# A change to a kernel

A Trainium2 kernel in raw Bass. Each change is traced through the code before it is run; then its result is given, and at the end why.

## The inputs

From the reference program:

~~~python
kernel_name = 'mk_vit_tower_postln_d2_tok_img512_r4_1fc5e0'
~~~

The reference program's inputs, by name, type and shape:

~~~text
x: float32 [32, 3, 96, 96]
L0_tok_W_main: float32 [64, 768]
L0_tok_b_main: float32 [64]
L0_tok_W_sx: float32 [16, 768]
L0_tok_b_sx: float32 [16]
L0_tok_W_sy: float32 [16, 768]
L0_tok_b_sy: float32 [16]
L0_tok_ln_g: float32 [128]
L0_tok_ln_b: float32 [128]
L0_attn_ke_w1: float32 [128, 128]
L0_attn_ke_b1: float32 [128]
L0_attn_ke_w2: float32 [128, 64]
L0_attn_ke_b2: float32 [64]
L0_attn_qe_w1: float32 [128, 128]
L0_attn_qe_b1: float32 [128]
L0_attn_qe_w2: float32 [128, 64]
L0_attn_qe_b2: float32 [64]
L0_attn_amp_w: float32 [128, 64]
L0_attn_amp_b: float32 [64]
L0_attn_v_w: float32 [128, 128]
L0_attn_v_b: float32 [128]
L0_attn_ln_g: float32 [128]
L0_attn_ln_b: float32 [128]
L0_attn_out_w: float32 [128, 128]
L0_attn_out_b: float32 [128]
L0_ffn_gamma: float32 [128]
L0_ffn_beta: float32 [128]
L0_ffn_Wd: float32 [64, 128, 128]
L0_ffn_spline_bases: float32 [64, 128, 16]
L0_ffn_spline_slopes: float32 [64, 128, 16]
L0_ffn_Wu: float32 [64, 128, 128]
L0_ffn_scale: float32 [64]
L1_attn_W_qkvb: float32 [1544, 128]
L1_attn_W_o: float32 [128, 512]
L1_attn_ln_g: float32 [128]
L1_attn_ln_b: float32 [128]
L1_ffn_gate_w: float32 [8, 128]
L1_ffn_w1: float32 [8, 512, 128]
L1_ffn_w2: float32 [8, 128, 512]
L1_ffn_w3: float32 [8, 512, 128]
L1_ffn_sw1: float32 [512, 128]
L1_ffn_sw2: float32 [128, 512]
~~~

## The kernel

This version passes the check below. Parts that the changes do not touch are left out, as marked.

~~~python
from contextlib import ExitStack
import concourse.bass as bass
from concourse import mybir
from concourse.alu_op_type import AluOpType as ALU
F32 = mybir.dt.float32
BF16 = mybir.dt.bfloat16
I32 = mybir.dt.int32
U8 = mybir.dt.uint8
ACT = mybir.ActivationFunctionType
X = mybir.AxisListType.X
D = 128
NIMG, NPATCH = 32, 36
TI = 11
PI = 3 * NPATCH
NI = TI * PI
NT = 9
N = NT * 128
# ... lines 18 to 23 left out
NH, HD = 8, 64
TURNS = 3 * HD + 1
INNER = 512
NOV = NT - 1
GRP = 4
# ... lines 29 to 35 stand in the diff
COLS = ["tok_bias", "ke_b1", "qe_b1", "ke_b2", "qe_b2", "amp_b", "ln_g", "ln_b", "gamma", "beta"]
def places():
    at, o = {}, 0
    for n, w in CONST:
# ... lines 40 to 42 left out
CAT, NCONST = places()
def vit_kernel(nc, A, out, stop=99, dbg=None):
    with ExitStack() as ctx:
        def sb(name, shape, dt=F32):
            return ctx.enter_context(nc.sbuf_tensor(name, shape, dt))
        cst = sb("cst", [128, NCONST])
        C = {n: cst[:, a:b] for n, (a, b) in CAT.items()}
# ... lines 50 to 59 left out
        regW = sb("regW", [128, 2 * E0 * 128])
        wd, wu = regW[:, 0:E0 * 128], regW[:, E0 * 128:]
        W1 = E1 * INNER
        w1, w3, w2 = regW[:, 0:W1], regW[:, W1:2 * W1], regW[:, 2 * W1:3 * W1]
# ... lines 64 to 67 left out
        w_heads = regW[:, 4608:4608 + 2 * NH * TURNS].rearrange("p (s x) -> p s x", x=TURNS)
        vbw = sb("vbw", [128, 512 + NH])
# ... lines 70 to 72 left out
        ball = sb("ball", [128, 4 * NI + 2 * (N + 128)])
        B = [ball[:, i * NI:(i + 1) * NI] for i in range(4)]
        B += [ball[:, 4 * NI + i * (N + 128):4 * NI + (i + 1) * (N + 128)] for i in range(2)]
# ... lines 76 to 90 left out
        key = sb("key", [128, NT, E0])
# ... lines 92 to 94 left out
        rk = sb("rk", [128, NT, E0])
# ... lines 96 to 108 left out
        def by_head(t):
            return t.rearrange("p (h e) -> p h e", h=NH)
        featT = regA[:, 0:6 * 2 * 12 * 65].rearrange("p (r s c x) -> p r s c x", r=6, s=2, x=65)
        xT = regW[:, 8192:8192 + N]
# ... lines 113 to 132 stand in the diff
        sg = regA[:, 4608:5632].rearrange("p (u i) -> p u i", u=2)
        gg = regA[:, 5632:6656].rearrange("p (u i) -> p u i", u=2)
        ov1 = regW[:, 13312:16384].rearrange("p (u w i) -> p u w i", u=2, w=3)
# ... lines 136 to 141 left out
        unperm = [regW[:, k * N:(k + 1) * N] for k in range(4)] + [fifth[:]]
        unperm += [B[i][:, 0:N] for i in (1, 2, 0, 5)]
        ps = ctx.enter_context(nc.psum_tensor("ps", [128, 4096], F32))
        def bank(b, n=512, p=128):
            return ps[0:p, b * 512:b * 512 + n]
        S = {}
# ... lines 148 to 153 left out
             "retr_ready", "h1_ready", "z1_ready", "tab_rest", "y_final", "sig_ready", "key_ps")
        sems("parts_high", "parts_rest", "parts_mid", "parts_low", "oh_ready", "rank_ps", "cnt_ready", "start_ps", "route_cols", "rows_ps", "pair_cols", "late_ps", "slots_ready", "pairs_ps", "pairs_ready",
             "perm_made", "perm_used", "unperm_made", "unsort_ps", "unsort_used", "tile_var", "tile_rstd", "hb_ready", "twice_ready", "sorted_ready", "win_ps", "upper_ps", "win_copied", "upper_copied", "upper_ready", "merged", "u_ready", "cell_ready", "first_cells", "ov0_ready", "yT_ps",
# ... lines 157 to 163 stand in the diff
        block = ctx.enter_context(nc.Block())
        count = {}
# ... lines 166 to 178 left out
        def done(eng, ins, name):
            post(ins, name)
            eng.wait_ge(S[name], count[name])
# ... lines 182 to 195 left out
            return job_bank(n)
        def job_bank(n):
# ... lines 198 to 205 stand in the diff
        UNITS = []
        for g in range(3):
            if g:
                UNITS += [("sum", g - 1, 1)]
            for h in range(NH):
# ... lines 211 to 213 left out
                if h == 4:
                    UNITS += [("sum", g, 0)]
# ... lines 216 to 225 stand in the diff
        NORM = {bk: NT + n + 1 for n, bk in enumerate(NORMS)}
        ACT_HALVES = {3: (0, 1), 4: (0, 1), 5: (0, 1), 6: (1,), 7: (1,), 8: (1,)}
# ... lines 228 to 234 left out
        def upto(eng, name, n):
            if n > 0:
                eng.wait_ge(S[name], n)
# ... lines 238 to 241 left out
        def _(sp):
            def load(dst, src, name):
                sp.dma_start(dst, src).then_inc(S[name], 16)
# ... lines 245 to 256 left out
            load(scale_row[:], A["scale"].partition_broadcast(128), "in_const")
# ... lines 258 to 262 left out
            sp.wait_ge(S["tok_ps"], 6)
            load(tab[0:E0, :], A["tab"], "in_tab")
            load(tab[E0:128, :], A["tab"], "in_tab")
            if stop > 3:
                for dst, n in ((sw1, "sw1"), (sw2, "sw2")):
                    load(dst, A[n], "in_ffn")
                sp.wait_ge(S["win_copied"], (HG + LG) * GRP)
# ... lines 270 to 278 stand in the diff
            if stop < 5:
                for n, v in (("in_wd", 16), ("in_wu", 16), ("in_att", 16), ("in_tab", 32), ("in_qkv", 48)):
                    sp.wait_ge(S[n], v)
            if stop == 1:
                sp.wait_ge(S["h0_ready"], 3)
                sp.dma_start(dbg[0:PI, :], HA[0:PI, :, :].rearrange("p a b -> p (a b)")).then_inc(S["stored"], 16)
            elif stop == 2:
                wait_used(sp, JOB["h1B", 2])
                sp.dma_start(dbg[:, 0:N], HB[:, 0:NT, :].rearrange("p a b -> p (a b)")).then_inc(S["stored"], 16)
            elif stop == 3:
                sp.wait_ge(S["h2_ready"], NT)
                sp.dma_start(dbg[:, 0:N], HA[:, 0:NT, :].rearrange("p a b -> p (a b)")).then_inc(S["stored"], 16)
            elif stop == 4:
                sp.wait_ge(S["h3_ready"], NT)
                sp.dma_start(dbg[:, 0:N], HB[:, 0:NT, :].rearrange("p a b -> p (a b)")).then_inc(S["stored"], 16)
            else:
                sp.wait_ge(S["y_final"], NT)
                sp.dma_start(out, HA[:, 0:NT, :]).then_inc(S["stored"], 16)
            sp.wait_ge(S["stored"], 16)
        @block.tensor
        def _(pe):
            I = C["ident"]
# ... lines 301 to 308 left out
            def job(what, g):
# ... lines 310 to 313 left out
                elif n >= 6:
                    pe.wait_ge(S["tok_used"], 3)
                elif n >= 2:
                    pe.wait_ge(S["tok_used"], 2)
                return job_bank(n)
            def tiles_T(what, g, src, p, groups, w):
                a, b = groups[g]
                o = job(what, g)
                for t in range(a, b):
                    last = nc.tensor.transpose(ps[:, o + (t - a) * w:o + (t - a) * w + w], src[0:p, t, :], I[0:p, 0:p])
# ... lines 324 to 438 left out
            def position_rows(o):
                for j in range(NT):
                    last = nc.tensor.matmul(ps[:, o + j * 128:o + (j + 1) * 128], pos[:, j:j + 1].to_broadcast([128, 128]),
                                            I, start=True, stop=True)
# ... lines 443 to 473 left out
                        nc.tensor.matmul(ps[0:NOV, o:o + E], late.to_broadcast([E, NOV]), C["triI"][0:E, 0:E], start=True, stop=True)
# ... lines 475 to 580 left out
            def tokens_T(g):
# ... lines 582 to 585 left out
                for t in range(a, b):
                    o = XT_BANK[g] * 512 + (t - a) * 128
                    last = nc.tensor.transpose(ps[:, o:o + 128], HA[:, t, :], I)
                post(last, "xT_ps")
# ... lines 590 to 594 left out
            def next_unit(*what):
                n = UNIT[what]
                assert n == count.get("unit_ps", 0)
                upto(pe, "unit_used", n - 1)
                return n
            def project_features(g, h, side):
                a, b = GROUPS[g]
                n = next_unit(SIDE[side], g, h)
                if h == 0 and side == 0:
                    pe.wait_ge(S["xT_done"], g + 1)
                w = w_heads[:, side * NH + h, :]
# ... lines 606 to 608 left out
            def gram(g, h):
                k = g * NH + h
# ... lines 611 to 614 left out
                upto(pe, "gram_used", k)
# ... lines 616 to 624 left out
            def query_sums(g, half):
                n = next_unit("sum", g, half)
                pe.wait_ge(S["unit_used"], UNIT["q", g, 4 * half + 3] + 1)
                for s_ in range(2):
                    for i in range(4):
                        f = featT[:, (g * NH + 4 * half + i) % 6, s_]
                        last = nc.tensor.matmul(unit_at(n, 0, 384)[32 * i:32 * i + 32, :].rearrange("p (c t) -> p c t", t=32),
                                                f[:, 0, 32:33].to_broadcast([128, 32]), f[:, :, 33:65], start=(s_ == 0), stop=(s_ == 1))
                post(last, "unit_ps")
            def query_sums_T(g, half):
                n = UNIT["sum", g, half]
                pe.wait_ge(S["sums_copied"], 2 * g + half + 1)
                for t in range(3):
                    last = nc.tensor.transpose(unit_at(n, 1)[:, t * 128:(t + 1) * 128], sumsT[:, t * 128:(t + 1) * 128], I)
                last.then_inc(S["sums_ps"], 1)
            def values(g, half):
                n = next_unit("v", g, half)
# ... lines 642 to 663 stand in the diff
                g = GROUP[b]
                pe.wait_ge(S["delta_done"], b + 1)
                pe.wait_ge(S["scores_ready"], g + 1)
                if b == 0:
                    pe.wait_ge(S["beta_done"], 1)
                elif b < 4:
                    pe.wait_ge(S["ot_done"], b)
# ... lines 671 to 676 stand in the diff
                    o = O_BANK[b][h // 4] * 512 + h % 4 * 65
                    for p in BLOCKS:
                        last = nc.tensor.matmul(ps[p, o:o + 65], causal[g % 2][p, (b - GROUPS[g][0]) * NH + h, :],
                                                delta[PLACE[b]][p, h, :], start=True, stop=True)
                    if h % 4 == 3:
                        last.then_inc(S["o_ps"], 1)
            def outputs_T(b):
                pe.wait_ge(S["o_done"], 2 * (b + 1) - scaled_by_act(b))
                upto(pe, "o_scaled", scaled_by_act(b))
                for i in range(4):
                    o = O_BANK[b][0] * 512 + i * 128
                    last = nc.tensor.transpose(ps[:, o:o + 128], outs[PLACE[b]][:, i * 128:(i + 1) * 128], I)
                last.then_inc(S["ot_ps"], 1)
            def project(b):
                o = O_BANK[b][1] * 512
                pe.wait_ge(S["ot_done"], b + 1)
                nc.tensor.matmul(ps[:, o:o + 128], I, HA[:, b, :], start=True, stop=False)
                for i in range(4):
                    last = nc.tensor.matmul(ps[:, o:o + 128], outT[PLACE[b]][:, i * 128:(i + 1) * 128],
# ... lines 696 to 698 left out
            def ffn_tokens_T(n):
                a, b = FIRST6[n]
                pe.wait_ge(S["h3_ready"], b)
                for t in range(a, b):
                    last = nc.tensor.transpose(ps[:, 2560 + (t - a) * 128:2560 + (t - a + 1) * 128], HB[:, t, :], I)
# ... lines 704 to 713 left out
            def shared_up(count_):
                for _ in range(count_):
# ... lines 716 to 722 left out
                        pe.wait_ge(S["sh_early_done"], 1 if n == 9 else 2)
                    o = shared_bank(n) * 512
# ... lines 725 to 740 stand in the diff
                    if g and h == 0:
                        query_sums(g - 1, 1)
                    project_features(g, h, 0)
                    if g and h == 0:
                        gram(g - 1, NH - 1)
# ... lines 746 to 751 left out
                    if g == 0 and h == 2:
                        pe.wait_ge(S["xT_done"], 3)
                        for t in range(NT):
                            last = mm(XT_BANK[1] * 512 + t * NH, xT[:, t * 128:(t + 1) * 128], w_beta, NH)
# ... lines 756 to 769 left out
                    if g == 0 and h == 1:
                        tokens_T(2)
# ... lines 772 to 786 stand in the diff
            project(3)
            outputs_T(4)
# ... lines 789 to 798 stand in the diff
            project(6)
            outputs_T(7)
            project(7)
            outputs_T(8)
# ... lines 803 to 866 left out
        def _(act):
# ... lines 868 to 917 left out
            nc.scalar.activation(tab_hi, tab, ACT.Copy).then_inc(S["tab_high"], 1)
# ... lines 919 to 932 left out
            for g, (a, b) in enumerate(TILES9):
                o = wait_full(act, "z1T", g)
                post(nc.scalar.activation(sgT[:, a * 128:b * 128], ps[:, o:o + (b - a) * 128], ACT.Sign,
                                          scale=Cc["gamma"], bias=Cc["beta"]), "job_act")
            def part_copies(r, src, between=lambda: None):
                act.wait_ge(S["z1_ready" if r == 0 else "h3_ready"], 3 if r == 0 else NT)
                flat = src[:, 0:NT, :].rearrange("p t d -> p (t d)")
                nc.scalar.activation(parts[0], flat, ACT.Copy).then_inc(S["parts_high"], 1)
                between()
                act.wait_ge(S["parts_rest"], r + 1)
                nc.scalar.activation(parts[1], rest, ACT.Copy).then_inc(S["parts_mid"], 1)
            part_copies(0, HA)
            for k in range(8):
# ... lines 946 to 948 left out
                nc.scalar.activation(tab_lo[:, c], tab[:, c], ACT.Copy).then_inc(S["tab_low"], 1)
# ... lines 950 to 952 left out
            def copy_windows(p):
                for g in range(HG + LG):
# ... lines 955 to 960 left out
                    for i in range(GRP):
                        o = (g % 2) * 512 + i * 128
                        ins = nc.scalar.activation(B[5][:, bass.ds(at[i], 128)], ps[:, o:o + 128], ACT.Copy)
                        done(act, ins, "win_copied")
            def rows_out(r):
                act.wait_ge(S["yT_ps"], r + 1)
                post(nc.scalar.activation(B[4][:, 0:N], ps[:, 1536:1536 + N], ACT.Copy), "accs_copied")
            act.wait_ge(S["perm_used"], NT)
            act.wait_ge(S["pairs_ready"], 1)
            post(nc.scalar.activation(B[4][:, 0:N].rearrange("p (g n) -> p g n", g=3),
                                      ps[:, 1536:3072].rearrange("p (g n) -> p g n", g=3)[:, :, 0:384], ACT.Identity,
                                      scale=Cc["gamma"], bias=Cc["beta"]), "sorted_ready")
            copy_windows(0)
            done(act, nc.scalar.activation(B[5][:, 0:N], B[5][:, 0:N], ACT.Sigmoid), "hn_ready")
            post(nc.scalar.activation(B[2][:, 0:N], B[5][:, 0:N], ACT.Copy, scale=float(GRID)), "u_ready")
            for c in range(3):
                act.wait_ge(S["tab_ps"], c + 1)
                o = c * 1024
                post(nc.scalar.activation(picked[:, :, c * 384:(c + 1) * 384],
                                          ps[:, o:o + 1024].rearrange("p (v n) -> p v n", v=2)[:, :, 0:384], ACT.Copy), "first_cells")
            act.wait_ge(S["cell_ready"], 1)
            for g in range(1, GRID):
                if g >= 3:
                    act.wait_ge(S["tab_used"], 3 * (g - 2))
                post(nc.scalar.activation(masks[:, g % 2, :], B[1][:, 0:N], ACT.Relu, bias=C["from_cell"][:, g:g + 1]), "mask_ready")
# ... lines 986 to 988 left out
            post(nc.scalar.activation(HB[:, 0:NT, :], HB[:, 0:NT, :], ACT.Copy, scale=2.0), "twice_ready")
            act.wait_ge(S["in_heads"], 16)
            for c in (slice(0, 2), slice(HD, HD + 1)):
                nc.scalar.activation(w_heads[:, :, c], w_heads[:, :, c], ACT.Copy, scale=-1.0).then_inc(S["edges_ready"], 1)
            if stop == 3:
                return
            def relu_parts(g, h, side):
                n, k = UNIT[SIDE[side], g, h], g * 2 * NH + 2 * h + side
# ... lines 997 to 1000 left out
                nc.scalar.activation(halves[:, k % 2, 1, :], unit_at(n, 0, 384), ACT.Relu, scale=-1.0).then_inc(S["relu_done"], 1)
            def copy_gram(g, h):
                k = g * NH + h
                act.wait_ge(S["gram_ps"], k + 1)
                if h == 0:
# ... lines 1006 to 1016 stand in the diff
                d = delta[PLACE[b]]
                nc.scalar.activation(d[:, :, 64], hscs[:, b, 1, :], ACT.Copy)
                nc.scalar.activation(d[:, :, 0:64], by_head(bank(E_BANK[b])), ACT.Copy).then_inc(S["delta_done"], 1)
            def scale_outputs(b):
                upto(act, "ot_ps", b if b < 4 else b - 2)
                for h in ACT_HALVES[b]:
                    act.wait_ge(S["o_recip"], scaled_by_act(b - 1) + ACT_HALVES[b].index(h) + 1)
                    for i in range(4):
                        o = O_BANK[b][h] * 512 + i * 65
                        last = nc.scalar.activation(by_head(outs[PLACE[b]])[:, 4 * h + i, :], ps[:, o:o + 64], ACT.Copy,
                                                    scale=hscs[:, b, 5, 4 * h + i:4 * h + i + 1])
                    last.then_inc(S["o_scaled"], 1)
            def outputs_T(b):
                act.wait_ge(S["ot_ps"], b + 1)
                upto(act, "y_ps", b if b < 4 else b - 2)
                nc.scalar.activation(outT[PLACE[b]], bank(O_BANK[b][0]), ACT.Copy).then_inc(S["ot_done"], 1)
            def tokens_T(g):
                a, b = GROUPS[g]
                act.wait_ge(S["xT_ps"], g + 1)
                post(nc.scalar.activation(xT[:, a * 128:b * 128], ps[:, XT_BANK[g] * 512:XT_BANK[g] * 512 + 384], ACT.Copy), "xT_done")
            def ffn_tokens_T(n):
                a, b = FIRST6[n]
                act.wait_ge(S["h3T_ps"], n + 1)
                post(nc.scalar.activation(h3T[:, a * 128:b * 128], ps[:, 2560:2560 + (b - a) * 128], ACT.Copy), "h3T_ready")
# ... lines 1041 to 1046 left out
            for g in range(3):
                for h in range(NH):
                    if g and h == 0:
                        copy_sums(g - 1, 1)
# ... lines 1051 to 1056 stand in the diff
                        act.wait_ge(S["beta_ps"], 1)
                        nc.scalar.activation(beta[:], bank(XT_BANK[1], NT * NH).rearrange("p (t h) -> p t h", h=NH),
                                             ACT.Sigmoid).then_inc(S["beta_done"], 1)
# ... lines 1060 to 1062 left out
                    if h == 4:
                        copy_sums(g, 0)
                    if g == 0 and h == 1:
# ... lines 1066 to 1089 stand in the diff
            scale_outputs(7)
            outputs_T(6)
            scale_outputs(8)
            outputs_T(7)
            outputs_T(8)
# ... lines 1095 to 1098 left out
            def early_shared(n):
                a, b, o = ((0, 4, 3072), (4, 6, 3840))[n]
                act.wait_ge(S["sh_early_ps"], n + 1)
                post(nc.scalar.activation(sh_early[:, a * 128:b * 128], ps[:, o:o + (b - a) * 128], ACT.Copy), "sh_early_done")
# ... lines 1103 to 1108 left out
            post(nc.scalar.activation(B[4][:, 0:N].rearrange("p (g n) -> p g n", g=3),
                                      ps[:, 1536:3072].rearrange("p (g n) -> p g n", g=3)[:, :, 0:384], ACT.Copy), "sorted_ready")
# ... lines 1111 to 1118 left out
            def result(k):
# ... lines 1120 to 1124 left out
                post(nc.scalar.activation(B[5][:, bass.ds(starts[k % 4], 128)], ps[:, 2048 + (k % 2) * 512:2176 + (k % 2) * 512],
                                          ACT.Copy), "y1_copied")
            def late_down(k):
                if k == E1:
                    places[:] = late_weights(act, 0, NOV, (E1 - 1) * INNER)
                post(nc.scalar.activation(ov1[:, k % 2, 2, :], w2[:, bass.ds(places[k - E1], INNER)], ACT.Copy), "ov_down_ready")
# ... lines 1131 to 1141 left out
        def _(pool):
            done(pool, nc.gpsimd.memset(mhalf[:], -0.5), "pool_step")
# ... lines 1144 to 1174 left out
                for i in range(NT):
                    tile_inv_sqrt(n0 + i + 1, i)
            pool.wait_ge(S["accs_copied"], 1)
# ... lines 1178 to 1183 stand in the diff
                    nc.gpsimd.tensor_tensor(HA[:, b, :], HA[:, b, :], R["l1_b"], ALU.add).then_inc(S["hb_ready"], 1)
                tile_inv_sqrt(NORM[b, k], b)
# ... lines 1186 to 1192 left out
        def _(dve):
            def step(ins):
                done(dve, ins, "dve_step")
# ... lines 1196 to 1204 left out
            def norm_scaled(src, dst, p, a, b, n):
                dve.wait_ge(S["rstd_ready"], n)
                for i in range(a, b):
                    last = nc.vector.tensor_scalar(dst[0:p, i, :], src[0:p, i, :], mv[0:p, i, 0:1], rstd[0:p, i:i + 1],
                                                   ALU.subtract, ALU.mult)
# ... lines 1210 to 1214 left out
            def over_tiles(row, p, t):
                return row[0:p, :].unsqueeze(1).to_broadcast([p, t, 128])
            def shifted_channels(g):
                a, b = TILES4[g]
                dve.wait_ge(S["tok_own"], g + 1)
                own = B[1][:, a * PI:b * PI]
                far = ps[:, (2 * g + 1) * 512:(2 * g + 1) * 512 + (b - a) * PI]
                for q in range(4):
                    p = slice(32 * q, 32 * q + 16)
                    if q < 2:
                        x, y = own[p].rearrange("p (m j) -> p m j", j=6), far[p].rearrange("p (m j) -> p m j", j=6)
                    else:
                        x, y = own[p].rearrange("p (b i) -> p b i", i=36), far[p].rearrange("p (b i) -> p b i", i=36)
# ... lines 1228 to 1282 left out
            nc.vector.tensor_copy(trib[:], C["triS"]).then_inc(S["consts_made"], 1)
# ... lines 1284 to 1441 left out
            def unsort_and_norm(r, n0, name, between=lambda i: None):
                for i in range(NT):
                    dve.wait_ge(S["unsort_ps"], r * NT + i + 1)
# ... lines 1445 to 1481 left out
            for g in range(1, GRID):
                m = masks[:, g % 2, :]
                dve.wait_ge(S["mask_ready"], g)
                for c in range(3):
# ... lines 1486 to 1491 left out
                    post(nc.vector.copy_predicated(dst, m[:, c * 384:(c + 1) * 384].unsqueeze(1).to_broadcast([128, 2, 384]), src), "tab_used")
                    n += 1
            dve.wait_ge(S["tab_used"], n)
            step(nc.vector.tensor_tensor(lp, lp, picked[:, 1, :], ALU.mult))
            done(dve, nc.vector.tensor_tensor(lp, picked[:, 0, :], lp, ALU.subtract), "hs_ready")
# ... lines 1497 to 1499 left out
            def product(g, h, side, low):
                n, r = UNIT[SIDE[side], g, h], g * NH + h
# ... lines 1502 to 1507 left out
                ins = nc.vector.scalar_tensor_tensor(featT[:, r % 6, low, :, 0 if side else 33:32 if side else 65],
                                                     unit_at(n, 1, 384).rearrange("p (c t) -> p c t", t=32), 0.0,
                                                     halves[:, k % 2, low, :].rearrange("p (c t) -> p c t", t=32),
                                                     ALU.min if low else ALU.max, ALU.mult)
# ... lines 1512 to 1520 left out
            def own(ins):
                own_steps[0] += 1
                ins.then_inc(S["l1_step"], 1)
                dve.wait_ge(S["l1_step"], own_steps[0])
            def query_sums(g, half):
                n = UNIT["sum", g, half]
                a, b = GROUPS[g]
                dve.wait_ge(S["sums_ps"], 2 * g + half + 1)
                post(nc.vector.tensor_scalar(hscs[:, a:b, 3, 4 * half:4 * half + 4],
                                             unit_at(n, 1, 384).rearrange("p (t i x) -> p t i x", t=3, i=4)[:, :, :, 0], 8.0 * EPS, None,
                                             ALU.mult), "unit_used")
            def group_scales(g):
                a, b = GROUPS[g]
                dve.wait_ge(S["gram_used"], NH * (g + 1))
                own(nc.vector.reciprocal(hscs[:, a:b, 1, :], graw[g % 2][:, :, :, 32]))
                if g == 0:
                    dve.wait_ge(S["beta_done"], 1)
                own(nc.vector.tensor_tensor(hscs[:, a:b, 0, :], hscs[:, a:b, 1, :], beta[:, a:b, :], ALU.mult))
                own(nc.vector.tensor_tensor(hscs[:, a:b, 2, :], hscs[:, a:b, 1, :], hscs[:, a:b, 0, :], ALU.mult))
            def scaled_values(g, half):
                n = UNIT["v", g, half]
                dve.wait_ge(S["unit_ps"], n + 1)
                for i, t in enumerate(range(2 * half, min(2 * half + 2, 3))):
# ... lines 1544 to 1550 stand in the diff
                r = graw[g % 2]
                gk = gk4[:, 0:768].rearrange("p (t h x) -> p t h x", t=3, h=NH)
                own(nc.vector.tensor_tensor(gk, r[:, :, :, 0:32], hscs[:, a:b, 2, :].unsqueeze(3).to_broadcast([128, 3, NH, 32]), ALU.mult))
                gk = gk4[:, 0:768].rearrange("p (q x) -> p q x", x=32)
                own(nc.vector.tensor_tensor(gk, gk, C["maskU"].unsqueeze(1).to_broadcast([128, 24, 32]), ALU.mult))
            def causal_scores(g):
                if g >= 2:
                    dve.wait_ge(S["o_ps"], 2 * GROUPS[g - 2][1])
                nc.vector.tensor_tensor(causal[g % 2].rearrange("p (t h) x -> p t h x", t=3), graw[g % 2][:, :, :, 33:65],
                                        C["maskT"].unsqueeze(1).unsqueeze(1).to_broadcast([128, 3, NH, 32]),
                                        ALU.mult).then_inc(S["scores_ready"], 1)
            def to_lanes(g):
# ... lines 1563 to 1579 stand in the diff
                    dve.wait_ge(S["o_ps"], 2 * b + h + 1)
                    if h == 0:
                        upto(dve, "ot_ps", b if b < 4 else b - 2)
                    o = bank(O_BANK[b][h], 260).rearrange("p (h e) -> p h e", h=4)
                    hs_ = slice(4 * h, 4 * h + 4)
                    own(nc.vector.scalar_tensor_tensor(hsc[:, 4, hs_], o[:, :, 64], 8.0, hsc[:, 3, hs_], ALU.mult, ALU.add))
                    if h in ACT_HALVES.get(b, ()):
                        nc.vector.reciprocal(hsc[:, 5, hs_], hsc[:, 4, hs_]).then_inc(S["o_recip"], 1)
                        continue
                    own(nc.vector.reciprocal(hsc[:, 5, hs_], hsc[:, 4, hs_]))
                    nc.vector.tensor_tensor(by_head(outs[PLACE[b]])[:, hs_, :], o[:, :, 0:64],
                                            hsc[:, 5, hs_].unsqueeze(2).to_broadcast([128, 4, 64]), ALU.mult).then_inc(S["o_done"], 1)
            def add_projected(b):
                dve.wait_ge(S["y_ps"], b + 1)
                y = bank(O_BANK[b][1], 128)
# ... lines 1595 to 1597 left out
                done(dve, nc.vector.scalar_tensor_tensor(HB[:, b, :], y, mv[:, b, 0:1], R["l1_g"], ALU.subtract, ALU.mult), "y_done")
            def norm_affine(j):
                dve.wait_ge(S["tile_rstd"], NORM[j, 0])
                dve.wait_ge(S["hb_ready"], j + 1)
                own(nc.vector.scalar_tensor_tensor(HB[:, j, :], HB[:, j, :], rstd[:, j:j + 1], HA[:, j, :], ALU.mult, ALU.add))
                tile_stats(HB, j)
            def last_norm(b):
                post(tile_norm(HB, b, NORM[b, 1]), "h3_ready")
            own(nc.vector.memset(gk4[:], 0.0))
            for g in range(3):
                for i in range(2 * NH):
# ... lines 1609 to 1622 left out
                        decayed_gram(g - 1)
                    if g and i == 3:
                        to_lanes(g - 1)
# ... lines 1626 to 1665 stand in the diff
            norm_affine(3)
            add_projected(5)
            norm_affine(4)
            last_norm(3)
            norm_affine(5)
            outputs(6)
            last_norm(4)
            last_norm(5)
            outputs(7)
            outputs(8)
            add_projected(6)
            add_projected(7)
            norm_affine(6)
            add_projected(8)
            norm_affine(7)
            last_norm(6)
            norm_affine(8)
            last_norm(7)
            last_norm(8)
            dve.wait_ge(S["gate_ps"], 2)
            lg = key[:, :, 0:E1]
            step(nc.vector.tensor_copy(lg, ps[:, 3584:3584 + NT * E1].rearrange("p (t e) -> p t e", e=E1)))
            step(nc.vector.tensor_reduce(kmax[:], lg, X, ALU.max))
            done(dve, nc.vector.tensor_tensor(wtop[:], kmax[:], kmax[:], ALU.subtract), "top_ready")
            step(nc.vector.tensor_tensor(lg, lg, kmax[:].unsqueeze(2).to_broadcast([128, NT, E1]), ALU.is_equal))
            step(nc.vector.tensor_tensor(lg, lg, C["prefer"].unsqueeze(1).to_broadcast([128, NT, E1]), ALU.mult))
            step(nc.vector.tensor_reduce(kmax[:], lg, X, ALU.max))
            done(dve, nc.vector.tensor_tensor(oh[:, :, 0, 0:E1], lg, kmax[:].unsqueeze(2).to_broadcast([128, NT, E1]), ALU.is_equal), "oh_ready")
# ... lines 1694 to 1697 left out
            for k in range(E1 + NOV):
# ... lines 1699 to 1706 left out
                post(nc.vector.tensor_tensor(gg[:, k % 2, :], ps[:, (k % 2) * 1024 + 512:(k % 2) * 1024 + 1024], sg[:, k % 2, :],
                                             ALU.mult), "g_done")
# ... lines 1709 to 1711 left out
            step(nc.vector.tensor_tensor(scl[:], scl[:], wtop[:], ALU.mult))
# ... lines 1713 to 1716 left out
def pack(a):
# ... lines 1718 to 1751 left out
    o["scale"] = a["L0_ffn_scale"]
# ... lines 1753 to 1758 left out
    w = a["L1_attn_W_qkvb"].reshape(NH, 3 * HD + 1, 128)
    q = np.arange(HD)
    turns = np.concatenate([np.roll(q, 2), np.roll(q, 1), q[-1:], q])
    o["qkw"] = np.concatenate([w[:, i * HD + turns].reshape(NH * TURNS, 128) for i in range(2)], axis=0).T
    o["vbw"] = np.concatenate([w[:, 2 * HD:3 * HD].reshape(NH * HD, 128), w[:, 3 * HD]], axis=0).T
# ... lines 1764 to 1769 left out
    o["sw2"] = a["L1_ffn_sw2"].reshape(128, 4, 128).transpose(2, 1, 0).reshape(128, -1)
    c = {}
# ... lines 1772 to 1778 stand in the diff
    c["slot"] = np.broadcast_to(np.arange(N), (128, N))
    c["tile_end"] = np.broadcast_to(np.arange(1, 9) * 128, (128, 8))
# ... lines 1781 to 1792 left out
    o["consts"] = np.concatenate([np.asarray(c[n], f) for n, _ in CONST], axis=1)
# ... lines 1794 to 1805 left out
~~~

## The check

Each version is built for the chip and then run in the instruction-level simulator with its race detector on. The run must end, and the outputs must be finite and agree with the reference within bounds. A version can fail by a data race, a semaphore race, a deadlock, NaN or inf, wrong values, a read of memory that it has not written, or a refusal by the build. The simulator fills memory that was never written with NaN and refuses most reads of bytes that still belong to an earlier tile.

## Change 1, to the kernel above

~~~diff
--- before.py
+++ after.py
@@ -29,7 +29,7 @@
 TILES4 = [(0, 4), (4, 8), (8, 11)]
 FIRST_CHUNKS = [(0, 1), (1, 2), (2, 4), (4, 6)]
 TILES9 = [(0, 4), (4, 8), (8, 9)]
-CONST = [("ident", 128), ("maskimg", PI), ("maskU", 32), ("maskT", 32), ("triS", 128), ("triI", 128),
+CONST = [("ident", 128), ("maskimg", PI), ("maskU", 32), ("minus_first", 1), ("maskT", 32), ("triS", 128), ("triI", 128),
          ("slot", N), ("tile_end", 8), ("expert1", E0), ("invnorm", 1), ("sin_scale", 1), ("sin_bias", 1), ("kcol", 1), ("k128", 1),
          ("slotcol", NT), ("keybias", E0), ("prefer", E1), ("one", 1), ("from_cell", GRID)]
 ROWS = ["tok_g", "tok_b", "v_b", "out_b", "l1_g", "l1_b"]
@@ -113,20 +113,24 @@
         halves = regW[:, 9344:10880].rearrange("p (n s x) -> p n s x", n=2, s=2)
         graw = [regW[:, a:a + 1560].rearrange("p (t h x) -> p t h x", h=NH, x=65) for a in (10880, 12440)]
         solved = regW[:, 14000:15024]
-        inverse_T = solved.rearrange("p (q t) -> p q t", t=32)
+        lower_left = [regW[:, a:a + 768].rearrange("p (t h x) -> p t h x", h=NH, x=32) for a in (0, 768)]
+        firsts = [by_head(ball[:, a:a + 512]) for a in (3088, 3600)]
+        crossed = [by_head(ball[:, a:a + 512]) for a in (4112, 4624)]
+        inverse_T = ball[:, 5136:5904].rearrange("p (q t) -> p q t", t=32)
         causal = [ball[:, a:a + 768].rearrange("p (q t) -> p q t", t=32) for a in (0, 768)]
         sumsT = regW[:, 15536:15920]
         homes = [attw[:, 0:512], tokw[:, 1024:1536], sgT[:, 0:1024].bitcast(F32), ohs[:, 0:1024].bitcast(F32),
                  ball[:, 6144:6656], ball[:, 6656:7168]]
         rhs_v = [by_head(t) for t in homes]
-        gk4, lower = sb("gk4", [128, NH * 128]), sb("lower", [128, NH * 128])
+        gk4, lower = sb("gk4", [128, NH * 128]), sb("lower", [128, 2 * 528])
         ov_wd, ov_wu = gk4, lower
-        lower3 = lower.rearrange("p (s t) -> p s t", t=32)
+        lower3 = lower[:, 0:1024].rearrange("p (s t) -> p s t", t=32)
+        pair16 = lower.rearrange("p (c x) -> p c x", c=2)[:, :, 0:512].rearrange("p c (s t) -> p c s t", t=32)
         term = k64.rearrange("p a b -> p (a b)")
         PLACE = [0, 0, 0, 0, 1, 2, 0, 1, 2]
-        delta = [by_head(t) for t in (rk.rearrange("p a b -> p (a b)")[:, 0:NH * 65], regW[:, 12440:12960], regW[:, 12960:13480])]
+        delta = [by_head(t) for t in (rk.rearrange("p a b -> p (a b)")[:, 0:NH * 65], ball[:, 1536:2056], ball[:, 2056:2576])]
         outs = [regW[:, 15024:15536], regW[:, 9344:9856], regW[:, 9856:10368]]
-        outT = [key.rearrange("p a b -> p (a b)")[:, 0:512], regW[:, 10368:10880], regW[:, 13480:13992]]
+        outT = [key.rearrange("p a b -> p (a b)")[:, 0:512], regW[:, 10368:10880], ball[:, 2576:3088]]
         hscs = sb("hscs", [128, NT, 6, NH])
         beta = sb("beta", [128, NT, NH])
         gs = regA[:, 0:4 * N]
@@ -157,7 +161,7 @@
              "accs_copied", "hn_ready", "posrow_ready")
         sems("tab_split", "tab_high", "tab_low", "tab_ps", "tab_used", "mask_ready", "hs_ready", "h2_ready")
         sems("edges_ready", "unit_ps", "unit_used", "relu_done", "signs_set", "gram_ps", "gram_used", "sums_copied", "sums_ps", "beta_ps", "beta_done",
-             "xT_ps", "xT_done", "scores_ready", "solved", "e_ps", "delta_done",
+             "xT_ps", "xT_done", "scores_ready", "solved", "half_zero", "half_ready", "inverse_ready", "first_ps", "first_done", "cross_ps", "cross_done", "e_ps", "delta_done",
              "o_ps", "o_done", "o_recip", "o_scaled", "ot_ps", "ot_done", "y_ps", "y_done", "l1_step")
         sems("h3_ready", "h3T_ready", "gate_ps", "s1_ps", "s1_used", "sh_ps", "sh_early_ps", "sh_early_done", "sh_added", "up_ps", "silu_done", "g_done",
              "y1_ps", "y1_copied", "ov_up_ready", "ov_down_ready", "h3T_ps", "top_ready", "wtop_exp")
@@ -198,8 +202,8 @@
             return ((n + 6) % 8) * 512
         UNIT_BANKS = [(5, 6), (0, 1)]
         G_BANK = 2
-        E_BANK = [7, 7, 7, 7, 0, 7, 3, 1, 0]
-        O_BANK = [(3, 4), (3, 4), (3, 4), (3, 4), (1, 2), (0, 7), (4, 3), (2, 1), (7, 0)]
+        E_BANK = [7, 7, 7, 7, 0, 5, 3, 1, 6]
+        O_BANK = [(3, 4), (3, 4), (3, 4), (3, 4), (1, 2), (6, 7), (0, 4), (5, 2), (3, 7)]
         BLOCKS = [slice(32 * i, 32 * i + 32) for i in range(4)]
         GROUPS = [(0, 3), (3, 6), (6, 9)]
         GROUP = [g for g, (a, b) in enumerate(GROUPS) for _ in range(a, b)]
@@ -216,10 +220,8 @@
         UNITS += [("sum", 2, 1), ("v", 2, 0), ("v", 2, 1)]
         UNIT = {u: n for n, u in enumerate(UNITS)}
         SIDE = ("q", "k")
-        STEPS = [{3: (1, 3), 4: (3, 6), 5: (6, 9), 6: (9, 11), 7: (11, 13), 8: (13, 15), 9: (15, 17), 10: (17, 19), 11: (19, 21),
-                  12: (21, 23), 13: (23, 25), 14: (25, 28), 15: (28, 31)},
-                 {3: (1, 3), 4: (3, 7), 5: (7, 8), 6: (8, 11), 7: (11, 14), 8: (14, 15), 9: (15, 16), 10: (16, 17), 11: (17, 20),
-                  12: (20, 23), 13: (23, 25), 14: (25, 27), 15: (27, 31)}]
+        STEPS = {3: (1, 3)}
+        STEPS.update({i: (i - 1, i) for i in range(4, 16)})
         FIRST6 = ((0, 6), (6, 9))
         NORMS = [(0, 0), (0, 1), (1, 0), (1, 1), (2, 0), (2, 1), (3, 0), (4, 0), (3, 1), (5, 0), (4, 1), (5, 1),
                  (6, 0), (7, 0), (6, 1), (8, 0), (7, 1), (8, 1)]
@@ -270,9 +272,8 @@
                 sp.wait_ge(S["upper_copied"], HG * GRP)
                 sp.wait_ge(S["ov0_ready"], 1)
                 load(w_heads, A["qkw"], "in_heads")
-                sp.wait_ge(S["unsort_ps"], NT)
+                sp.wait_ge(S["e_ps"], NT)
                 load(w1, A["w1"], "in_ffn2")
-                sp.wait_ge(S["e_ps"], NT)
                 load(w3, A["w3"], "in_ffn2")
                 sp.wait_ge(S["y_ps"], NT)
                 load(w2, A["w2"], "in_ffn2")
@@ -642,22 +643,48 @@
                 for i, t in enumerate(range(GROUPS[g][0] + 2 * half, min(GROUPS[g][0] + 2 * half + 2, GROUPS[g][1]))):
                     last = nc.tensor.matmul(unit_at(n, i), xT[:, t * 128:(t + 1) * 128], w_v, start=True, stop=True)
                 post(last, "unit_ps")
-            def solve_all(b):
+            def solve_firsts(b):
                 g = GROUP[b]
-                pe.wait_ge(S["solved"], g + 1)
+                pe.wait_ge(S["inverse_ready"], g + 1)
                 pe.wait_ge(S["unit_used"], UNIT["v", g, (b - GROUPS[g][0]) // 2] + 1)
                 if b == 0:
                     pe.wait_ge(S["xT_done"], 3)
-                if b == 4:
+                elif b < 4:
+                    pe.wait_ge(S["delta_done"], b)
+                elif b < 6:
                     pe.wait_ge(S["unit_used"], len(UNITS))
-                elif b >= 6:
+                else:
                     pe.wait_ge(S["ot_done"], b - 2)
-                else:
-                    upto(pe, "delta_done", min(b, 4))
                 for h in range(NH):
                     o = E_BANK[b] * 512 + h * 64
                     for p in BLOCKS:
                         last = nc.tensor.matmul(ps[p, o:o + 64], inverse_T[p, (b - GROUPS[g][0]) * NH + h, :], rhs_v[b % 6][p, h, :],
+                                                start=True, stop=True)
+                last.then_inc(S["first_ps"], 1)
+            def cross(b):
+                g = GROUP[b]
+                pe.wait_ge(S["first_done"], b + 1)
+                if b == 0:
+                    pe.wait_ge(S["xT_done"], 3)
+                elif b < 4:
+                    pe.wait_ge(S["ot_done"], b)
+                elif b >= 6:
+                    pe.wait_ge(S["delta_done"], b - 1)
+                pe.wait_ge(S["half_ready"], g + 1)
+                nc.tensor.matmul(bank(O_BANK[b][0]), I, homes[b % 6], start=True, stop=False)
+                for h in range(NH):
+                    o = O_BANK[b][0] * 512 + h * 64
+                    for p in BLOCKS:
+                        last = nc.tensor.matmul(ps[p, o:o + 64], lower_left[g % 2][p, b - GROUPS[g][0], h, :], firsts[b % 2][p, h, :],
+                                                start=False, stop=(h == NH - 1))
+                last.then_inc(S["cross_ps"], 1)
+            def solve_seconds(b):
+                g = GROUP[b]
+                pe.wait_ge(S["cross_done"], b + 1)
+                for h in range(NH):
+                    o = E_BANK[b] * 512 + h * 64
+                    for p in BLOCKS:
+                        last = nc.tensor.matmul(ps[p, o:o + 64], inverse_T[p, (b - GROUPS[g][0]) * NH + h, :], crossed[b % 2][p, h, :],
                                                 start=True, stop=True)
                 last.then_inc(S["e_ps"], 1)
             def outputs(b):
@@ -671,6 +698,8 @@
                     pe.wait_ge(S["y_done"], b)
                 elif b == 4:
                     pe.wait_ge(S["gram_used"], 3 * NH)
+                elif b == 5:
+                    pe.wait_ge(S["delta_done"], 4)
                 elif b >= 6:
                     pe.wait_ge(S["y_done"], b - 2)
                 for h in range(NH):
@@ -725,16 +754,11 @@
                     post(nc.tensor.matmul(ps[:, o:o + 384], sw1[:, c * 128:(c + 1) * 128], h3T[:, g * 384:(g + 1) * 384],
                                           start=True, stop=True), "s1_ps")
             def output_step(g, i):
-                c, k = divmod(i - 3, 5)
+                c, k = divmod(i - 1, 5)
                 if g == 2 and c >= 0:
                     if k == 0 and c:
                         project(c - 1)
-                    if k == 0:
-                        solve_all(c)
-                    elif k == 2:
-                        outputs(c)
-                    elif k == 4:
-                        outputs_T(c)
+                    (solve_firsts, cross, solve_seconds, outputs, outputs_T)[k](c)
             pe.wait_ge(S["edges_ready"], 2)
             for g in range(3):
                 for h in range(NH):
@@ -772,15 +796,20 @@
                     output_step(g, 2 * h + 1)
             query_sums(2, 1)
             gram(2, NH - 1)
-            outputs_T(2)
             query_sums_T(2, 1)
             values(2, 0)
             project(2)
             values(2, 1)
-            solve_all(3)
-            solve_all(4)
+            solve_firsts(3)
+            solve_firsts(4)
+            cross(3)
+            solve_firsts(5)
+            cross(4)
+            solve_seconds(3)
+            cross(5)
+            solve_seconds(4)
             outputs(3)
-            solve_all(5)
+            solve_seconds(5)
             outputs(4)
             outputs_T(3)
             outputs(5)
@@ -789,10 +818,16 @@
             project(4)
             outputs_T(5)
             project(5)
-            solve_all(6)
-            solve_all(7)
+            solve_firsts(6)
+            solve_firsts(7)
+            cross(6)
+            solve_firsts(8)
+            cross(7)
+            solve_seconds(6)
+            cross(8)
+            solve_seconds(7)
             outputs(6)
-            solve_all(8)
+            solve_seconds(8)
             outputs(7)
             outputs_T(6)
             outputs(8)
@@ -1006,11 +1041,26 @@
                     upto(act, "scores_ready", g - 1)
                 nc.scalar.activation(graw[g % 2][:, :, h, :], bank(G_BANK, 195).rearrange("p (t x) -> p t x", x=65),
                                      ACT.Copy).then_inc(S["gram_used"], 1)
+            def copy_lower_left(g):
+                act.wait_ge(S["gram_used"], NH * (g + 1))
+                if g == 0:
+                    act.wait_ge(S["half_zero"], 1)
+                if g >= 2:
+                    act.wait_ge(S["cross_ps"], GROUPS[g - 2][1])
+                nc.scalar.activation(lower_left[g % 2][:, :, :, 16:32], graw[g % 2][:, :, :, 16:32], ACT.Copy).then_inc(S["half_ready"], 1)
             def copy_sums(g, half):
                 n = UNIT["sum", g, half]
                 act.wait_ge(S["unit_ps"], n + 1)
                 upto(act, "sums_ps", 2 * g + half)
                 nc.scalar.activation(sumsT[:], unit_at(n, 0, 384), ACT.Copy).then_inc(S["sums_copied"], 1)
+            def copy_firsts(b):
+                act.wait_ge(S["first_ps"], b + 1)
+                upto(act, "cross_ps", b - 1)
+                nc.scalar.activation(firsts[b % 2], by_head(bank(E_BANK[b])), ACT.Copy, scale=C["minus_first"]).then_inc(S["first_done"], 1)
+            def copy_crossed(b):
+                act.wait_ge(S["cross_ps"], b + 1)
+                upto(act, "e_ps", b - 1)
+                nc.scalar.activation(crossed[b % 2], by_head(bank(O_BANK[b][0])), ACT.Copy).then_inc(S["cross_done"], 1)
             def delta_of(b):
                 act.wait_ge(S["e_ps"], b + 1)
                 upto(act, "o_ps", 2 * b if b < 4 else 2 * (b - 2))
@@ -1051,6 +1101,8 @@
                     relu_parts(g, h, 0)
                     if g and h == 0:
                         copy_gram(g - 1, NH - 1)
+                    if g and h == 1:
+                        copy_lower_left(g - 1)
                     if g == 0 and h == 1:
                         tokens_T(1)
                     if g == 0 and h == 2:
@@ -1066,24 +1118,34 @@
                         tokens_T(2)
                     if g == 2:
                         for i in (2 * h, 2 * h + 1):
-                            c, k = divmod(i - 3, 5)
-                            if c >= 0 and k == 0:
-                                delta_of(c)
-                            elif c >= 0 and k == 4:
-                                outputs_T(c)
+                            c, k = divmod(i - 1, 5)
+                            if c >= 0 and k != 3:
+                                (copy_firsts, copy_crossed, delta_of, None, outputs_T)[k](c)
             copy_sums(2, 1)
             copy_gram(2, NH - 1)
-            outputs_T(2)
+            copy_lower_left(2)
+            copy_firsts(3)
+            copy_firsts(4)
+            copy_crossed(3)
+            copy_firsts(5)
+            copy_crossed(4)
             delta_of(3)
+            copy_crossed(5)
             delta_of(4)
+            scale_outputs(3)
             delta_of(5)
-            scale_outputs(3)
             outputs_T(3)
             scale_outputs(4)
             outputs_T(4)
             scale_outputs(5)
             outputs_T(5)
+            copy_firsts(6)
+            copy_firsts(7)
+            copy_crossed(6)
+            copy_firsts(8)
+            copy_crossed(7)
             delta_of(6)
+            copy_crossed(8)
             delta_of(7)
             scale_outputs(6)
             delta_of(8)
@@ -1178,6 +1240,8 @@
             for s_, sign in ((0, 1.0), (1, -1.0)):
                 nc.gpsimd.memset(featT[:, :, s_, :, 32], sign).then_inc(S["signs_set"], 1)
             unsort(0)
+            pool.wait_ge(S["unsort_ps"], NT)
+            nc.gpsimd.memset(regW[:, 0:1536], 0.0).then_inc(S["half_zero"], 1)
             for b, k in NORMS:
                 if k == 0:
                     pool.wait_ge(S["y_ps"], b + 1)
@@ -1544,7 +1608,7 @@
                     b = GROUPS[g][0] + t
                     upto(dve, "e_ps", b - 5)
                     last = nc.vector.tensor_tensor(rhs_v[b % 6], unit_at(n, i).rearrange("p (h e) -> p h e", h=NH),
-                                                   hscs[:, b, 0, :].unsqueeze(2).to_broadcast([128, NH, 64]), ALU.mult)
+                                                   graw[g % 2][:, t, :, 32:33].to_broadcast([128, NH, 64]), ALU.mult)
                 post(last, "unit_used")
             def decayed_gram(g):
                 a, b = GROUPS[g]
@@ -1563,17 +1627,22 @@
                 own(nc.vector.transpose(lower3, gk4.rearrange("p (q t) -> p t q", t=32)))
             def solve_rows(a, b):
                 for j in range(a, b):
-                    n, rest_ = 31 - j, lower3[:, 0:j, j + 1:32]
-                    t = term[:, 0:n * j].rearrange("p (s t) -> p s t", t=n)
+                    n, rest_ = 15 - j, pair16[:, :, 0:j, j + 1:16]
+                    t = term[:, 0:2 * n * j].rearrange("p (c s t) -> p c s t", c=2, t=n)
                     if n:
-                        own(nc.vector.tensor_tensor(t, lower3[:, 0:j, j:j + 1].to_broadcast([128, j, n]),
-                                                    lower3[:, j:j + 1, j + 1:32].to_broadcast([128, j, n]), ALU.mult))
+                        own(nc.vector.tensor_tensor(t, pair16[:, :, 0:j, j:j + 1].to_broadcast([128, 2, j, n]),
+                                                    pair16[:, :, j:j + 1, j + 1:16].to_broadcast([128, 2, j, n]), ALU.mult))
                         own(nc.vector.tensor_tensor(rest_, rest_, t, ALU.add))
             def from_lanes(g):
                 own(nc.vector.memset(lower[:, 0:1024:33], 1.0))
+                done(dve, nc.vector.transpose(solved.rearrange("p (q t) -> p t q", t=32), lower3.rearrange("p s t -> p t s")), "solved")
+                a, b = GROUPS[g]
                 if g:
                     dve.wait_ge(S["e_ps"], GROUPS[g - 1][1])
-                nc.vector.transpose(solved.rearrange("p (q t) -> p t q", t=32), lower3.rearrange("p s t -> p t s")).then_inc(S["solved"], 1)
+                nc.vector.tensor_tensor(inverse_T.rearrange("p (t h) x -> p t h x", h=NH),
+                                        solved[:, 0:768].rearrange("p (t h x) -> p t h x", h=NH, x=32),
+                                        hscs[:, a:b, 2, :].unsqueeze(3).to_broadcast([128, 3, NH, 32]),
+                                        ALU.mult).then_inc(S["inverse_ready"], 1)
             def outputs(b):
                 hsc = hscs[:, b]
                 for h in range(2):
@@ -1626,40 +1695,39 @@
                     if g and i == 4:
                         causal_scores(g - 1)
                     if g and i >= 3:
-                        solve_rows(*STEPS[g - 1][i])
-                    c, k = divmod(i - 3, 5)
+                        solve_rows(*STEPS[i])
+                    c, k = divmod(i - 1, 5)
                     if g == 2 and c >= 0:
-                        if k == 2:
+                        if k == 3:
                             outputs(c)
-                            if c:
-                                last_norm(c - 1)
                         if c and k == 0:
                             add_projected(c - 1)
                         if c and k == 1:
                             norm_affine(c - 1)
+                        if c and k == 2:
+                            last_norm(c - 1)
                 if g:
                     from_lanes(g - 1)
             query_sums(2, 1)
             group_scales(2)
             decayed_gram(2)
             to_lanes(2)
-            solve_rows(1, 5)
             scaled_values(2, 0)
             scaled_values(2, 1)
-            solve_rows(5, 7)
+            solve_rows(1, 3)
             add_projected(2)
             causal_scores(2)
+            solve_rows(3, 4)
+            norm_affine(2)
+            solve_rows(4, 7)
+            last_norm(2)
             solve_rows(7, 9)
-            norm_affine(2)
-            solve_rows(9, 13)
-            last_norm(2)
+            outputs(3)
+            solve_rows(9, 11)
+            outputs(4)
+            solve_rows(11, 13)
+            outputs(5)
             solve_rows(13, 15)
-            outputs(3)
-            solve_rows(15, 21)
-            outputs(4)
-            solve_rows(21, 27)
-            outputs(5)
-            solve_rows(27, 31)
             from_lanes(2)
             add_projected(3)
             add_projected(4)
@@ -1772,7 +1840,8 @@
     i, j = np.arange(128)[:, None], np.arange(128)[None, :]
     c["ident"] = i == j
     c["maskimg"] = ((i // NPATCH == j // NPATCH) & (i <= j) & (i < PI))[:, :PI]
-    c["maskU"] = -1.0 * (j[:, :32] < i % 32)
+    c["maskU"] = -1.0 * ((j[:, :32] < i % 32) & (j[:, :32] // 16 == i % 32 // 16))
+    c["minus_first"] = -1.0 * (i % 32 < 16)
     c["maskT"] = i % 32 <= j[:, :32]
     c["triS"] = i < j
     c["triI"] = i <= j
~~~

### Trace

1. The hunks in order.
 - `CONST` gains `minus_first` (1 column).
 - Views: `lower_left` at regW 0:1536, `firsts` at ball 3088:4112, `crossed` at 4112:5136, `inverse_T` at 5136:5904; `delta[1:]` and `outT[2]` go to ball 1536:3088; `lower` grows to 1056, with `pair16`.
 - Semaphores `half_zero`, `half_ready`, `inverse_ready`, `first_*`, `cross_*`.
 - `E_BANK` and `O_BANK` for b=5..8; `STEPS` now 1..14.
 - SP: `w1` load after `e_ps` NT.
 - PE: `solve_all` becomes `solve_firsts`, `cross`, `solve_seconds`, plus order.
 - ACT: `copy_lower_left`, `copy_firsts`, `copy_crossed`, order.
 - Pool: memset of regW 0:1536.
 - DVE: `scaled_values` operand, `solve_rows`, `from_lanes`, order.
 - Host: `maskU`, `minus_first`.

2. Is the algebra the same? Let n = `graw[...,32]`; `hscs` slot 1 is 1/n, slot 0 beta/n, slot 2 beta/n². The old right side was v·beta/n. The new one is v·n, and `inverse_T` is the block inverse times slot 2 of its contraction partition, so the product is Inv·(v·beta/n). The old strict lower entry was G·slot2[i]; its off-diagonal part is now subtracted as raw G before slot 2 is applied. `minus_first` is -1 for rows 0-15 of each 32 and 0 for the rest, so rows 16-31 of `lower_left` contribute zero. First rows pass through unchanged, because columns 0:16 are zero. The algebra closes.

3. Does `pair16` address both diagonal blocks? Block c starts at 528c. The lower block starts at 16·32+16 = 528. Its last element is 528+15·32+15 = 1023, inside the 1024 elements that `lower3` writes. For j=1, n=14: term size 28. For j=7, n=8: 112. For j=14, n=1: 28. j=15 needs nothing. `STEPS` gives (1,3),(3,4)...(14,15); the g=2 tail gives (1,3),(3,4),(4,7),(7,9),(9,11),(11,13),(13,15). All are covered. The pads 1024:1056 are never read. The transpose puts source j on the partition and i innermost, so the slot 2 scale by partition is right.

4. Who writes `lower_left` before it is read? Pool waits `unsort_ps` NT and zeroes 0:1536 after the PE's reads of `unperm[0]` and `unperm[1]`. ACT waits `half_zero` for g=0 and writes columns 16:32. PE waits `half_ready` g+1. For g=2, slot 0 is reused after `cross_ps` 3, which means cross(2). The `w1` DMA over 0:4096 now waits `e_ps` 9, which follows cross(8) on PE. Written and freed in order.

5. Do the moved ball views collide? delta 1536:2576, outT 2576:3088, firsts to 4112, crossed to 5136, inverse_T to 5904; causal ends at 1536 and homes begin at 6144, so they are disjoint. The round-0 `B[4]` data lies under 4752:6032; DVE has waited every `unsort_ps` before writing `inverse_T`, and ACT's first write follows `first_ps`, behind `inverse_ready`. The place of `h3T` and `sh_early` is left out.

6. Is `graw` read after being overwritten? `scaled_values(0,*)` reads slot 0. The g=2 gram copy needs `gram_ps` of g=2, whose features need later DVE unit increments. `group_scales` waits `gram_used` first. The home of b=6 waits `e_ps` 1, after both PE reads of b=0's right side.

7. Buffer reuse. `copy_firsts(b)` waits `cross_ps` b-1, which is cross(b-2). `copy_crossed(b)` waits `e_ps` b-1, which is seconds(b-2). `from_lanes(1)` waits `e_ps` 3 and `from_lanes(2)` waits 6 before the single `inverse_T` is rewritten. These counts match.

8. Banks. b=0: cross writes bank 3; `inverse_ready` carries `beta_done` through `group_scales`. b=1..3: bank 7 after `delta_done` b, bank 3 after `ot_done` b. b=4: banks 0, 1, 2 after all units and grams. b=5: 5 and 6 after all units, 7 after `delta_done` 4. b=6: 3 after `ot_done` 4, 0 after `delta_done` 5, 4 after `y_done` 4. b=7: 1 after `ot_done` 5, 5 after `delta_done` 6, 2 after `y_done` 5. b=8: 6 after `ot_done` 6, 3 after `delta_done` 7, 7 after `y_done` 6. Each matches the old owner of the bank.

9. Does `cross` accumulate properly? One full 512-column identity matmul with `start=True` sets the bits of bank × all quadrants. The 32 block matmuls use `start=False` and add. The PSUM page of the Trainium skill says a matmul without `first_mm` adds where the bit is set and that `last_mm` has no effect on hardware. The row tiles write different quadrants.

10. Can it hang in the loop? i=1: firsts(0), inverse_ready 1 from g=1's end. i=2: cross needs ACT's i=1 item, in h=0. i=3: seconds needs ACT's i=2 item in h=1. Middle, i=9: outputs(1) needs `delta_of(1)`, ACT's i=8 item in h=4, behind both relus of h=4. The exact position of `output_step(g, 2*h)` is left out; the visible odd call ends the body. i=15: outputs_T(2) needs DVE outputs(2) at i=14.

11. Can the tail hang? PE: f3 f4 c3 f5 c4 s3 c5 s4 o3 s5 o4. ACT: cf3 cf4 cc3 cf5 cc4 d3 cc5 d4 scale3 d5. s5 needs cc5, before scale3; o5 needs d5, after scale3, whose `o_recip` follows o3. Last group: c8 waits `delta_done` 7, which needs s6, issued before it. s8 needs cc8, which precedes scale6. DVE `from_lanes(2)` after outputs(5) waits `e_ps` 6, already issued. No cycle.

12. Does the following code suit the new banks? `ffn_tokens_T(0)` writes banks 5 and 6. `project(7)` has waited `ot_done` 8, freeing 5; outputs(8) needed delta(8), freeing 6. The products of b=6, 7, 8 now sit in banks 4, 2, 7 instead of 3, 1, 0, read by DVE until `y_done`. Early shared results use bank 7 at 3840. Whether PE waits `y_done` there, and what `shared_bank` gives, is left out. The hidden users of `ov_wu`, now 1056 wide, are also unseen.

13. Operands. The Copy with a [128,1] scale already occurs in `scale_outputs`. Four-dimensional DVE patterns occur in `causal_scores`. The growth is 132 bytes per partition.

14. Forecast: no fault follows from the printed lines. The riskiest new access with visible guards is cross(8) in bank 3, closed by `delta_done` b-1. The residual risk is the feed-forward start against `y` in bank 7, which unseen lines decide. A pass is the likelier result.

Verdict before the run: it passes the check (chance of passing: 66 in 100).

### Result

The version passed the check.

## Why change 1 passed

A near version failed with a data race:

~~~text
RaceCondition: Single-core race (core 0)
READ(regW) without proper synchronization with prior op WRITE(regW) which is Activation instruction #219, but this READ is only synchronized with Activation instructions through #215.
Prior Instruction I-6291 : ACT Activation wait:S[gram_ps]>=8 out=[dt.float32@regW_set+11335:[[16384, 128], [520, 3], [1, 65]]] in=[dt.float32@ps_set+1024:[[4096, 128], [1, 195]], 0, 1, 0] func=ActivationFunctionType.Copy  update:S[gram_used]++1
[cut]
~~~

From that version to this one:

~~~diff
--- before.py
+++ after.py
@@ -677,5 +677,5 @@
                     for p in BLOCKS:
                         last = nc.tensor.matmul(ps[p, o:o + 64], lower_left[g % 2][p, b - GROUPS[g][0], h, :], firsts[b % 2][p, h, :],
-                                                start=False, stop=True)
+                                                start=False, stop=(h == NH - 1))
                 last.then_inc(S["cross_ps"], 1)
             def solve_seconds(b):
@@ -1043,4 +1043,5 @@
                                      ACT.Copy).then_inc(S["gram_used"], 1)
             def copy_lower_left(g):
+                act.wait_ge(S["gram_used"], NH * (g + 1))
                 if g == 0:
                     act.wait_ge(S["half_zero"], 1)
@@ -1101,4 +1102,5 @@
                     if g and h == 0:
                         copy_gram(g - 1, NH - 1)
+                    if g and h == 1:
                         copy_lower_left(g - 1)
                     if g == 0 and h == 1:
~~~

The change adds an ACT read of data that ACT itself has just written. `copy_gram` fills `graw[g % 2][:, :, h, :]` and `copy_lower_left` reads columns 16:32 of all eight heads. Both run on ACT, and the checker does not take queue order as completion.

The line that keeps it right is `act.wait_ge(S["gram_used"], NH * (g + 1))`. For g=0 it waits for 8, which is the eighth increment, posted by head 7's copy.

The near version lacks that line. Its message names a write at regW offset 11335 with `wait:S[gram_ps]>=8`. 10880 + 7·65 = 11335, so this is head 7 of group 0 in `graw[0]`. The reader, not named, is likely `copy_lower_left(0)`, which that version issued directly after `copy_gram(g - 1, NH - 1)`. It was synchronized only through Activation #215, while the write is #219.

The passing version also calls it under `if g and h == 1:`. Distance alone orders nothing; the tail call `copy_lower_left(2)`, directly after `copy_gram(2, NH - 1)`, was not moved and rests on the wait.

The rule comes from the message. The Vector page of the Trainium skill reports the same kind of hazard on ScalarE: an accumulator output used as the next op's `scale` is read stale. The near version was not run on a chip.

The trace in hindsight. The forecast was right, but the trace missed the most fragile access. Step 4 follows `half_zero`, `half_ready` and `cross_ps`; step 6 follows `graw` only against later overwriting. Neither quotes the `gram_used` wait in `copy_lower_left`, so the same-engine read after write was never tested.

The bank handovers of step 8, the semaphore counts of step 7 and the sizes of steps 3 and 13 recount correctly.

Step 4's "0:4096" rests on `E1`, whose value is not printed. Step 5 left the place of `h3T` and `sh_early` open, step 10 the `output_step(g, 2*h)` call, and step 12 the guard of bank 7 and the users of `ov_wu`. The pass settles these for the checker only.

To carry over. When a change adds an ACT read of a buffer that earlier ACT copies fill, look for a wait on those copies' own semaphore at the full count. Neither queue order nor moving the call later stands in for it, unless the new place is behind a wait or an explicit drain that already covers the copies.
